# A change to a kernel

A Trainium2 kernel in Tile for eight cores. Each change is traced through the code before it is run; then its result is given, and at the end why.

## The inputs

From the reference program:

~~~python
kernel_name = 'mk_seq_preln_d1_jaxref_r4_5ad24f'
_drawn_inputs = setup_float32
def setup_float32(seed: int=0):
    np.random.seed(seed)
    _w = jnp.asarray
    def _L0_attn_setup():
        import jax, jax.numpy as jnp
        import numpy as np
        EMB = 256
        HEADS = 16
        key = jax.random.key(0)
        ks = jax.random.split(key, 6)
        s = 1.0 / np.sqrt(EMB)
        x = jax.random.normal(ks[0], (2, 512, EMB), dtype=jnp.float32)
        Wk = jax.random.normal(ks[1], (EMB, EMB), dtype=jnp.float32) * s
        Wq = jax.random.normal(ks[2], (EMB, EMB), dtype=jnp.float32) * s
        Wv = jax.random.normal(ks[3], (EMB, EMB), dtype=jnp.float32) * s
        Wo = jax.random.normal(ks[4], (EMB, EMB), dtype=jnp.float32) * s
        bo = jax.random.normal(ks[5], (EMB,), dtype=jnp.float32) * s
        return {'x': x, 'Wk': Wk, 'Wq': Wq, 'Wv': Wv, 'Wo': Wo, 'bo': bo}
    _L0_attn_in = _L0_attn_setup()
    def _L0_ffn_setup():
        import jax, jax.numpy as jnp
        import numpy as np
        B, T, D = (4, 512, 256)
        H, DH, E, SEL = (8, 64, 5, 2)
        def _topk_mask(logits, k):
            _, idx = jax.lax.top_k(logits, k)
            return jnp.sum(jax.nn.one_hot(idx, logits.shape[-1], dtype=logits.dtype), axis=-2)
        key = jax.random.key(0)
        ks = jax.random.split(key, 7)
        s = 0.02
        x = jax.random.normal(ks[0], (B, T, D), dtype=jnp.float32)
        Wq = jax.random.normal(ks[1], (D, H * DH), dtype=jnp.float32) * s
        Wk = jax.random.normal(ks[2], (D, H * DH), dtype=jnp.float32) * s
        Ws = jax.random.normal(ks[3], (D, H * E), dtype=jnp.float32) * s
        Wd = jax.random.normal(ks[4], (D, H * E), dtype=jnp.float32) * s
        Wv = jax.random.normal(ks[5], (E, D, DH), dtype=jnp.float32) * s
        Wo = jax.random.normal(ks[6], (E, DH, D), dtype=jnp.float32) * s
        return {'x': x, 'Wq': Wq, 'Wk': Wk, 'Ws': Ws, 'Wd': Wd, 'Wv': Wv, 'Wo': Wo}
    _L0_ffn_in = _L0_ffn_setup()
    _d = {'L0_attn_x': _L0_attn_in['x'], 'L0_attn_Wk': _L0_attn_in['Wk'], 'L0_attn_Wq': _L0_attn_in['Wq'], 'L0_attn_Wv': _L0_attn_in['Wv'], 'L0_attn_Wo': _L0_attn_in['Wo'], 'L0_attn_bo': _L0_attn_in['bo'], 'L0_ffn_Wq': _L0_ffn_in['Wq'], 'L0_ffn_Wk': _L0_ffn_in['Wk'], 'L0_ffn_Ws': _L0_ffn_in['Ws'], 'L0_ffn_Wd': _L0_ffn_in['Wd'], 'L0_ffn_Wv': _L0_ffn_in['Wv'], 'L0_ffn_Wo': _L0_ffn_in['Wo']}
    _x0 = _d['L0_attn_x']
    _d['L0_attn_x'] = jax.random.normal(jax.random.fold_in(jax.random.key(0), 1), (32, 512, 256), dtype=_x0.dtype)
    del _x0
    return _d
def setup_float32(seed=0):
    import zlib
    import numpy as np
    out = dict(_drawn_inputs(seed))
    spreads = {}
    factors = {'L0_attn_Wk': 2.908,
     'L0_attn_Wq': 2.859,
     'L0_ffn_Wq': 8.0,
     'L0_ffn_Wk': 8.0,
     'L0_ffn_Ws': 6.204,
     'L0_ffn_Wd': 5.668,
     'L0_ffn_Wv': 2.857,
     'L0_ffn_Wo': 2.765}
    for name, (base, spread) in spreads.items():
        noise = np.random.default_rng([zlib.crc32(name.encode()), seed]).standard_normal(out[name].shape)
        drawn = base * np.exp(spread * noise) if base else spread * noise
        out[name] = jnp.asarray(drawn.astype(out[name].dtype))
    for name, factor in factors.items():
        out[name] = (out[name] * factor).astype(out[name].dtype)
    return out
def setup_inputs():
    return {k: jnp.asarray(v).astype(jnp.bfloat16) for k, v in setup_float32(0).items()}
~~~

## The kernel

This version passes the check below. Lines that stand in the diff are not repeated here, as marked.

~~~python
import concourse.tile as tile
import concourse.bass as bass
from concourse import mybir
from concourse.masks import make_identity
dt = mybir.dt
A = mybir.AluOpType
F = mybir.ActivationFunctionType
AX = mybir.AxisListType
BF = dt.bfloat16
FP = dt.float32
HF = dt.float16
NB = 4
def input_shard_spec():
    return {"L0_attn_x": (("core_a", "core_b", "hbm"), None, None)}
def kernel(tc, ins, outs):
    nc = tc.nc
    x = ins["L0_attn_x"]
    out = outs[0]
    eps_ln = 1e-5
    from contextlib import ExitStack
    with ExitStack() as es:
        cst = es.enter_context(tc.sbuf_pool(name="cst", bufs=1))
        b2 = es.enter_context(tc.sbuf_pool(name="b2", bufs=2))
        b3 = es.enter_context(tc.sbuf_pool(name="b3", bufs=3))
        x4 = es.enter_context(tc.sbuf_pool(name="x4", bufs=4))
        pp = es.enter_context(tc.sbuf_pool(name="pp", bufs=8))
        psS = es.enter_context(tc.psum_pool(name="psS", bufs=3))
        psM = es.enter_context(tc.psum_pool(name="psM", bufs=2))
        xt = [cst.tile([128, 4, 256], BF, name=f"x{b}") for b in range(NB)]
        for b in range(1):
            nc.sync.dma_start(out=xt[b][:], in_=x[b].rearrange("(p t) d -> p t d", t=4))
        ident = cst.tile([128, 128], BF, name="ident")
        make_identity(nc, ident[:])
        identh = cst.tile([128, 128], HF, name="identh")
        wnat = {}
        for i, n in enumerate(["Wk", "Wq", "Wv", "Wo"]):
            wnat[n] = cst.tile([128, 2, 256], BF, name=f"nat{n}")
            eng = nc.scalar if i % 2 == 0 else nc.sync
            eng.dma_start(out=wnat[n][:], in_=ins["L0_attn_" + n][:].rearrange("(c p) i -> p c i", p=128))
        for b in range(1, NB):
            nc.sync.dma_start(out=xt[b][:], in_=x[b].rearrange("(p t) d -> p t d", t=4))
        bo = cst.tile([128, 256], BF, name="bo")
        nc.sync.dma_start(out=bo[:], in_=ins["L0_attn_bo"][:].unsqueeze(0).broadcast_to([128, 256]))
        wq2 = cst.tile([128, 2, 512], BF, name="wq2")
        nc.sync.dma_start(out=wq2[:], in_=ins["L0_ffn_Wq"][:].rearrange("(c p) n -> p c n", p=128))
        wk2 = cst.tile([128, 2, 512], BF, name="wk2")
        nc.sync.dma_start(out=wk2[:], in_=ins["L0_ffn_Wk"][:].rearrange("(c p) n -> p c n", p=128))
        wvg = cst.tile([128, 2, 400], BF, name="wvg")
        for c in range(2):
            nc.sync.dma_start(out=wvg[:, c, 0:320].rearrange("p (e k) -> p e k", e=5),
                              in_=ins["L0_ffn_Wv"][:, 128 * c:128 * c + 128, :].rearrange("e p k -> p e k"))
        nc.sync.dma_start(out=wvg[:, :, 320:360], in_=ins["L0_ffn_Ws"][:].rearrange("(c p) n -> p c n", p=128))
        nc.sync.dma_start(out=wvg[:, :, 360:400], in_=ins["L0_ffn_Wd"][:].rearrange("(c p) n -> p c n", p=128))
        wo2 = cst.tile([128, 3, 256], BF, name="wo2")
        nc.gpsimd.memset(wo2[:, 2, :], 0.0)
        wo2f = ins["L0_ffn_Wo"][:].rearrange("e k d -> (e k) d")
        nc.sync.dma_start(out=wo2[:, 0:2, :], in_=wo2f[0:256, :].rearrange("(c p) d -> p c d", p=128))
        nc.sync.dma_start(out=wo2[0:64, 2, :], in_=wo2f[256:320, :])
        mhalf = cst.tile([128, 4], FP, name="mhalf")
        nc.gpsimd.memset(mhalf[:], -0.5)
        V1 = [cst.tile([128, 4, 336], HF, name=f"V1_{i}") for i in range(2)]
        V2 = [cst.tile([128, 4, 8, 66], HF, name=f"V2_{i}") for i in range(3)]
        for i in range(2):
            nc.gpsimd.memset(V1[i][:, :, 0:288].rearrange("p t (h d) -> p t h d", d=18)[:, :, :, 16:18], 1.0)
            nc.gpsimd.memset(V1[i][:, :, 288:336], 1.0)
        for i in range(3):
            nc.gpsimd.memset(V2[i][:, :, :, 64:66], 1.0)
        R1 = cst.tile([128, NB, 64], FP, name="R1")
        R2 = cst.tile([128, NB, 32], FP, name="R2")
# ... lines 70 to 95 stand in the diff
            for k in range(2):
                for t in range(n):
                    nc.tensor.transpose(tp[:, k, 128 * t:128 * t + 128], src[t][:, 128 * k:128 * k + 128], identh[:])
            d = b2.tile([128, 2, 128 * n], HF, name=name)
            with hp():
                nc.vector.tensor_copy(d[:], tp[:])
            return d
        def prep_first():
            def evac(eng, dst, src):
                if eng is nc.scalar:
                    nc.scalar.activation(dst, src, F.Copy)
                else:
                    eng.tensor_copy(dst, src)
            def wtrans(n, eng):
                tp = psM.tile([128, 2, 256], BF, name="m")
                for c in range(2):
                    for k in range(2):
                        nc.tensor.transpose(tp[:, k, 128 * c:128 * c + 128], wnat[n][:, c, 128 * k:128 * k + 128], ident[:])
                t = cst.tile([128, 2, 256], BF, name=f"wT{n}")
                evac(eng, t[:], tp[:])
                wT[n] = t
            src = [xt[0][:, t, :] for t in range(4)]
            bs = b3.tile([128, 4, 6], FP, name="bs4")
            mv = b3.tile([128, 4, 2], FP, name="mv4")
            for t in range(4):
                nc.vector.bn_stats(bs[:, t, :], src[t])
            for t in range(4):
                nc.vector.bn_aggr(mv[:, t, :], bs[:, t, :])
            ve = b3.tile([128, 4], FP, name="ve4")
            nc.vector.tensor_scalar(ve[:], mv[:, :, 1], eps_ln, None, A.add)
            rs = b3.tile([128, 4], FP, name="rs4")
            nc.gpsimd.tensor_tensor(rs[:], ve[:], mhalf[:], A.pow)
            wtrans("Wk", nc.scalar)
            wtrans("Wq", nc.scalar)
            nc.vector.tensor_copy(identh[:], ident[:])
            for par in range(2):
                nc.vector.tensor_reduce(pmask[:, par:par + 1], ident[:].rearrange("p (s two d) -> p s two d", two=2, d=16)[:, :, par, :], AX.XY, A.add)
            wtrans("Wv", nc.scalar)
            wtrans("Wo", nc.scalar)
            nm = b3.tile([128, 4], FP, name="nm4")
            nc.vector.scalar_tensor_tensor(nm[:], mv[:, :, 0], -1.0, rs[:], A.mult, A.mult)
            xn = b2.tile([128, 4, 256], HF, name="xn4")
            for t in range(4):
                nc.vector.tensor_scalar(xn[:, t, :], src[t], rs[:, t:t + 1], nm[:, t:t + 1], A.mult, A.add)
            tp = [psS.tile([128, 512], HF, name="S") for _ in range(2)]
            for t in range(4):
                for k in range(2):
                    nc.tensor.transpose(tp[k][:, 128 * t:128 * t + 128], xn[:, t, 128 * k:128 * k + 128], identh[:])
            xT = b2.tile([128, 2, 512], HF, name="xT1")
            evac(nc.vector, xT[:, 0, :], tp[0][:])
            evac(nc.scalar, xT[:, 1, :], tp[1][:])
            qT = b2.tile([128, 2, 512], HF, name="q1T")
            kT = b2.tile([128, 2, 2, 512], HF, name="k1T")
            for c in range(2):
                kd = b2.tile([128, 512], HF, name="kd")
                for w, dst, eng in (("Wk", kd[:], nc.vector), ("Wq", qT[:, c, :], nc.scalar)):
                    ps = psM.tile([128, 512], FP, name="m")
                    for k in range(2):
                        nc.tensor.matmul(ps[:], wT[w][:, k, 128 * c:128 * c + 128], xT[:, k, :], start=(k == 0), stop=(k == 1))
                    evac(eng, dst, ps[:])
                for par in range(2):
                    nc.vector.tensor_scalar(kT[:, c, par, :], kd[:], pmask[:, par:par + 1], None, A.mult)
            st[0].update(q1=qT, k1=kT)
            return xT
        def prep_first_v(xT):
            resid(0)
            for tp in range(2):
                ps = psM.tile([128, 2, 256], FP, name="m")
                for j in range(2):
                    t = 2 * tp + j
                    for k in range(2):
                        nc.tensor.matmul(ps[:, j, :], xT[:, k, 128 * t:128 * t + 128], wT["Wv"][:, k, :], start=(k == 0), stop=(k == 1))
                with hp():
                    nc.vector.tensor_copy(V1[0][:, 2 * tp:2 * tp + 2, 0:288].rearrange("p t (h d) -> p t h d", d=18)[:, :, :, 0:16], ps[:].rearrange("p t (h d) -> p t h d", d=16))
                yield 0.55, 0.6, 0
        def proj(w, xT, j, dst):
            ps = psM.tile([128, 512], FP, name="m")
            for k in range(2):
                nc.tensor.matmul(ps[:], w[:, k, 128 * j:128 * j + 128], xT[:, k, :], start=(k == 0), stop=(k == 1))
# ... lines 175 to 182 stand in the diff
            kT = b2.tile([128, 2, 2, 512], HF, name="k1T")
            for c in range(2):
# ... lines 185 to 192 stand in the diff
                for j in range(2):
                    t = 2 * c + j
                    for k in range(2):
                        nc.tensor.matmul(ps[:, j, :], xT[:, k, 128 * t:128 * t + 128], wT["Wv"][:, k, :], start=(k == 0), stop=(k == 1))
                with hp():
                    nc.vector.tensor_copy(V1[b % 2][:, 2 * c:2 * c + 2, 0:288].rearrange("p t (h d) -> p t h d", d=18)[:, :, :, 0:16], ps[:].rearrange("p t (h d) -> p t h d", d=16))
                yield 0.55, 0.6, 0
            st[b].update(q1=qT, k1=kT)
            resid(b)
# ... lines 202 to 212 stand in the diff
            yield 0.3, 0.35, 1
            ps = psM.tile([128, 2, 256], FP, name="m")
            for j in range(2):
                for k in range(2):
                    nc.tensor.matmul(ps[:, j, :], oT[:, k, 128 * j:128 * j + 128], wT["Wo"][:, k, :], start=(k == 0), stop=(k == 1))
# ... lines 218 to 224 stand in the diff
            xv = b2.tile([128, 2, 320], HF, name="xv")
            gl = b2.tile([128, 2, 16, 5], FP, name="gl")
            for j in range(2):
                ps = psM.tile([128, 400], FP, name="m")
                for k in range(2):
                    nc.tensor.matmul(ps[:], xT[:, k, 128 * j:128 * j + 128], wvg[:, k, :], start=(k == 0), stop=(k == 1))
                with hp():
# ... lines 232 to 305 stand in the diff
                for k in range(3):
# ... lines 307 to 321 stand in the diff
            if b == NB - 1:
                dst, sem = every3[half], cc.sems[NB - 1 + half]
                cc.remote_dma_broadcast_einops(dst[:], y[:, t0:t1 + 1, :].rearrange("p t d -> p (t d)"), remote_sem=sem, repeat="R p f -> S p R f")
                yield 0, 0, 3
                cc.wait_inc(sem, 16, acquire=[dst[:]])
                nc.sync.dma_start(out=ov[:, :, t0:t1 + 1, :], in_=dst[:].rearrange("p r (t d) -> p r t d", t=2))
            elif half == 1:
                cc.remote_dma_broadcast_einops(every[b][:], y[:].rearrange("p t d -> p (t d)"), remote_sem=cc.sems[b], repeat="R p f -> S R p f")
                yield 0, 0, 4
                cc.wait_inc(cc.sems[b], 16, acquire=[every[b][:]])
                nc.sync.dma_start(out=out[:].rearrange("(r b) (p t) d -> b r p (t d)", b=NB, t=4)[b], in_=every[b][:])
        class A1:
            def __init__(self, b, c, par, qt):
                self.b, self.c, self.par, self.qt = b, c, par, qt
            def S(self):
                b, c, par, qt = self.b, self.c, self.par, self.qt
                if "O1" not in st[b]:
                    st[b]["O1"] = b2.tile([128, 4, 256], HF, name="O1")
                qT, kT = st[b]["q1"], st[b]["k1"]
                S = [psS.tile([128, 2, 4, 128], FP, name="S") for _ in range(2)]
                for kt in range(4):
                    for s in range(4):
                        nc.tensor.matmul(S[s // 2][:, s % 2, kt, :], kT[32 * s:32 * s + 32, c, par, 128 * kt:128 * kt + 128],
                                         qT[32 * s:32 * s + 32, c, 128 * qt:128 * qt + 128], start=True, stop=True)
# ... lines 346 to 352 stand in the diff
                for s in range(4):
                    h = 8 * self.c + 2 * s + self.par
                    for kt in range(4):
                        nc.tensor.matmul(acc[:, self.qt % 2, s, :], self.P[s // 2][:, s % 2, kt, :], V1[b % 2][:, kt, 18 * h:18 * h + 64],
                                         start=(kt == 0), stop=(kt == 3))
            def PV(self, prev):
                if self.qt % 2 == 0:
                    return 0
                b, c, par, qt = self.b, self.c, self.par, self.qt
                acc = psM.tile([128, 2, 4, 64], FP, name="m")
                prev.pv(acc)
                self.pv(acc)
                o = ((c * 2 + par) * 2 + qt // 2) * 8
                r = R1[:, b, o:o + 8].rearrange("p (t s) -> p t s", t=2)
                dst = st[b]["O1"][:, qt - 1:qt + 1, 128 * c:128 * c + 128].rearrange("p t (s two d) -> p t s two d", two=2, d=16)[:, :, :, par, :]
                with hp():
                    nc.vector.reciprocal(r, acc[:, :, :, 16])
                    nc.vector.tensor_tensor(dst, acc[:, :, :, 0:16], r.unsqueeze(3).broadcast_to([128, 2, 4, 16]), A.mult)
                return 1.0
        class A2:
            def __init__(self, b, qh, p):
                self.b, self.qh, self.p = b, qh, p
            def S(self):
                b, qh, p = self.b, self.qh, self.p
                if "O2" not in st[b]:
                    st[b]["O2"] = b2.tile([128, 4, 8, 64], HF, name="O2")
                    st[b]["y"] = b2.tile([128, 4, 256], BF, name="y")
                qk2 = st[b]["qk2"]
                self.P = []
                for kh in range(2):
                    S = psS.tile([128, 2, 2, 256], FP, name="S")
                    for k in range(2):
                        for h in range(2):
                            kt = 2 * kh + k
                            nc.tensor.matmul(S[:, h, k, :], qk2[64 * h:64 * h + 64, p, 1, 128 * kt:128 * kt + 128],
                                             qk2[64 * h:64 * h + 64, p, 0, 256 * qh:256 * qh + 256], start=True, stop=True)
                    pt = pp.tile([128, 2, 2, 256], BF, name="P")
                    nc.scalar.activation(pt[:], S[:], F.Exp, scale=0.125)
                    self.P.append(pt)
            def PV(self, prev):
                b, qh, p, P = self.b, self.qh, self.p, self.P
                o = (qh * 4 + p) * 4
                acc = psM.tile([128, 2, 2, 65], FP, name="m")
                for h in range(2):
                    for j in range(2):
                        for kt in range(4):
                            nc.tensor.matmul(acc[:, j, h, :], P[kt // 2][:, h, kt % 2, 128 * j:128 * j + 128], V2[b % 3][:, kt, 2 * p + h, 0:65],
                                             start=(kt == 0), stop=(kt == 3))
                r = R2[:, b, o:o + 4].rearrange("p (t s) -> p t s", t=2)
                with hp():
                    nc.vector.reciprocal(r, acc[:, :, :, 64])
                    nc.vector.tensor_tensor(st[b]["O2"][:, 2 * qh:2 * qh + 2, 2 * p:2 * p + 2, :], acc[:, :, :, 0:64],
                                            r.unsqueeze(3).broadcast_to([128, 2, 2, 64]), A.mult)
        a1 = lambda b: [("a1", b, A1(b, c, par, qt)) for qh in range(2) for c in range(2) for par in range(2) for qt in (2 * qh, 2 * qh + 1)]
# ... lines 407 to 424 stand in the diff
                    r = next(th[1])
                    if r == "next":
                        fins.pop(0)
# ... lines 428 to 435 stand in the diff
                    done.add(th[0])
# ... lines 437 to 488 stand in the diff
~~~

## The check

Each version is built for the chip and then run in the instruction-level simulator with its race detector on. The run must end, and the outputs must be finite and agree with the reference within bounds. A version can fail by a data race, a semaphore race, a deadlock, NaN or inf, wrong values, a read of memory that it has not written, or a refusal by the build. The simulator fills memory that was never written with NaN and refuses most reads of bytes that still belong to an earlier tile. Tile gives a tile its slot at its first write; tiles of one tag take their slots in the order in which the code first writes them, while other ready work may be reordered; a deadlock over slots is found when the kernel is built.

## Change 1, to the kernel above

~~~diff
--- before.py
+++ after.py
@@ -70,26 +70,44 @@
         wT = {}
         pmask = cst.tile([128, 2], FP, name="pmask")
         st = [dict() for _ in range(NB)]
-        hp = lambda: tc.high_priority(offset=4000)
-        last_exp = [None]
-        def ln_apply(src, n, eng, prio):
+        from contextlib import nullcontext
+        hp = nullcontext
+        queue = {"D": [], "P": []}
+        order = [0]
+        def later(eng, chain, cost, fn, deadline=1000, ready=0):
+            order[0] += 1
+            queue[eng].append((deadline, order[0], chain, ready, cost, fn))
+            queue[eng].sort(key=lambda q: q[:2])
+        def pop(eng, now):
+            seen = set()
+            for q in queue[eng]:
+                if q[2] not in seen and q[3] <= now:
+                    queue[eng].remove(q)
+                    q[5]()
+                    return q[4]
+                seen.add(q[2])
+            return 0
+        def pending(chain):
+            return any(q[2] == chain for e in "DP" for q in queue[e])
+        def flush(chain):
+            for e in "DP":
+                for q in [q for q in queue[e] if q[2] == chain]:
+                    queue[e].remove(q)
+                    q[5]()
+        def ln_apply(src, n):
+            bs = b3.tile([128, n, 6], FP, name=f"bs{n}")
+            mv = b3.tile([128, n, 2], FP, name=f"mv{n}")
+            for t in range(n):
+                nc.vector.bn_stats(bs[:, t, :], src[t])
+            for t in range(n):
+                nc.vector.bn_aggr(mv[:, t, :], bs[:, t, :])
+            ve = b3.tile([128, n], FP, name=f"ve{n}")
+            nc.vector.tensor_scalar(ve[:], mv[:, :, 1], eps_ln, None, A.add)
+            rs = b3.tile([128, n], FP, name=f"rs{n}")
+            nc.gpsimd.tensor_tensor(rs[:], ve[:], mhalf[:, 0:n], A.pow)
             xn = b2.tile([128, n, 256], HF, name=f"xn{n}")
-            with tc.high_priority(offset=prio):
-                bs = b3.tile([128, n, 6], FP, name=f"bs{n}")
-                mv = b3.tile([128, n, 2], FP, name=f"mv{n}")
-                for t in range(n):
-                    ins = nc.vector.bn_stats(bs[:, t, :], src[t])
-                    if t == 0 and prio == 0:
-                        tc.add_manual_dep(ins.ins, last_exp[0].ins.name, mybir.DependencyInfo(mybir.DependencyClass.NoSync, mybir.DependencyReason.DATA), reason="pace")
-                    nc.vector.bn_aggr(mv[:, t, :], bs[:, t, :])
-                ve = b3.tile([128, n], FP, name=f"ve{n}")
-                nc.vector.tensor_scalar(ve[:], mv[:, :, 1], eps_ln, None, A.add)
-                rs = b3.tile([128, n], FP, name=f"rs{n}")
-                nc.gpsimd.tensor_tensor(rs[:], ve[:], mhalf[:, 0:n], A.pow)
-                nm = b3.tile([128, n], FP, name=f"nm{n}")
-                nc.vector.scalar_tensor_tensor(nm[:], mv[:, :, 0], -1.0, rs[:], A.mult, A.mult)
-                for t in range(n):
-                    eng.tensor_scalar(xn[:, t, :], src[t], rs[:, t:t + 1], nm[:, t:t + 1], A.mult, A.add)
+            for t in range(n):
+                nc.gpsimd.tensor_scalar(xn[:, t, :], src[t], mv[:, t, 0:1], rs[:, t:t + 1], A.subtract, A.mult)
             return xn
         def transpose_all(src, n, name):
             tp = psM.tile([128, 2, 128 * n], HF, name="m")
@@ -175,8 +193,8 @@
             with hp():
                 nc.vector.tensor_copy(dst, ps[:])
         def prep1(b):
-            xn = ln_apply([xt[b][:, t, :] for t in range(4)], 4, nc.gpsimd, 0)
-            yield 0, 1.6, 4
+            xn = ln_apply([xt[b][:, t, :] for t in range(4)], 4)
+            yield 0, 1.8, 4
             xT = transpose_all([xn[:, t, :] for t in range(4)], 4, "xT1")
             yield 0.6, 0.65, 1
             qT = b2.tile([128, 2, 512], HF, name="q1T")
@@ -185,8 +203,8 @@
                 kd = b2.tile([128, 512], HF, name="kd")
                 proj(wT["Wk"], xT, c, kd[:])
                 for par in range(2):
-                    nc.vector.tensor_scalar(kT[:, c, par, :], kd[:], pmask[:, par:par + 1], None, A.mult)
-                yield 0.55, 1.2, 0
+                    later("D", ("k", b), 0.27, lambda c=c, par=par, kd=kd: nc.vector.tensor_scalar(kT[:, c, par, :], kd[:], pmask[:, par:par + 1], None, A.mult), need[("p", b)])
+                yield 0.55, 0.6, 0
                 proj(wT["Wq"], xT, c, qT[:, c, :])
                 yield 0.55, 0.6, 0
                 ps = psM.tile([128, 2, 256], FP, name="m")
@@ -202,11 +220,12 @@
         def resid(b):
             st[b]["x2"] = x4.tile([128, 4, 256], FP, name="x2")
             for hf in range(2):
-                nc.gpsimd.tensor_tensor(st[b]["x2"][:, 2 * hf:2 * hf + 2, :], xt[b][:, 2 * hf:2 * hf + 2, :], bo[:].unsqueeze(1).broadcast_to([128, 2, 256]), A.add)
+                later("P", ("r", b), 1.1, lambda hf=hf: nc.gpsimd.tensor_tensor(st[b]["x2"][:, 2 * hf:2 * hf + 2, :], xt[b][:, 2 * hf:2 * hf + 2, :], bo[:].unsqueeze(1).broadcast_to([128, 2, 256]), A.add))
         def mid(b, hf):
             O1 = st[b]["O1"]
             ts = (2 * hf, 2 * hf + 1)
             if hf == 0:
+                flush(("r", b))
                 st[b]["mo"] = b3.tile([128, 4, 40, 2], HF, name="mo")
             x2, mo = st[b]["x2"], st[b]["mo"]
             oT = transpose_all([O1[:, t, :] for t in ts], 2, "oT")
@@ -218,7 +237,7 @@
             with hp():
                 nc.vector.tensor_tensor(x2[:, ts[0]:ts[1] + 1, :], ps[:], x2[:, ts[0]:ts[1] + 1, :], A.add)
             yield 0.8, 0.6, 0
-            xn = ln_apply([x2[:, t, :] for t in ts], 2, nc.gpsimd, 4000)
+            xn = ln_apply([x2[:, t, :] for t in ts], 2)
             yield 0, 1.0, 4
             xT = transpose_all([xn[:, j, :] for j in range(2)], 2, "xT2")
             yield 0.3, 0.35, 1
@@ -232,74 +251,92 @@
                     nc.vector.tensor_copy(gl[:, j, :, :], ps[:, 320:400].rearrange("p (g e) -> p g e", e=5))
                     nc.vector.tensor_scalar(xv[:, j, :], ps[:, 0:320], 0.5, None, A.mult)
                 yield 0.45, 0.55, 0
+            yield 0, 0, 1
             glf = gl[:].rearrange("p t g e -> p (t g) e")
             th = b2.tile([128, 2, 40], FP, name="th")
             nc.scalar.activation(th[:], gl[:, :, 0:8, :], F.Tanh, scale=0.5)
             m1 = b2.tile([128, 32], FP, name="m1")
-            nc.vector.tensor_reduce(m1[:], glf, AX.X, A.max)
             eq = b2.tile([128, 32, 5], FP, name="eq")
             m1b = m1[:].unsqueeze(2).broadcast_to([128, 32, 5])
-            nc.vector.tensor_tensor(eq[:], glf, m1b, A.is_equal)
-            nc.vector.scalar_tensor_tensor(eq[:], eq[:], -1e30, glf, A.mult, A.add)
-            nc.vector.tensor_reduce(m1[:], eq[:], AX.X, A.max)
             msk = b2.tile([128, 2, 80], HF, name="msk")
-            nc.vector.tensor_tensor(msk[:].rearrange("p t (g e) -> p (t g) e", e=5), glf, m1b, A.is_ge)
             wv = b2.tile([128, 2, 40, 2], HF, name="wv")
-            for j in range(2):
-                nc.vector.scalar_tensor_tensor(wv[:, j, :, :], th[:, j, :].unsqueeze(2).broadcast_to([128, 40, 2]), 1.0,
-                                               msk[:, j, 0:40].unsqueeze(2).broadcast_to([128, 40, 2]), A.add, A.mult)
-            yield 0, 1.5, 0
+            ch, dl = ("v", b, hf), need[("m", b, hf)]
+            def top_a():
+                nc.vector.tensor_reduce(m1[:], glf, AX.X, A.max)
+                nc.vector.tensor_tensor(eq[:], glf, m1b, A.is_equal)
+            def top_b():
+                nc.vector.scalar_tensor_tensor(eq[:], eq[:], -1e30, glf, A.mult, A.add)
+                nc.vector.tensor_reduce(m1[:], eq[:], AX.X, A.max)
+            def top_c():
+                nc.vector.tensor_tensor(msk[:].rearrange("p t (g e) -> p (t g) e", e=5), glf, m1b, A.is_ge)
+                for j in range(2):
+                    nc.vector.scalar_tensor_tensor(wv[:, j, :, :], th[:, j, :].unsqueeze(2).broadcast_to([128, 40, 2]), 1.0,
+                                                   msk[:, j, 0:40].unsqueeze(2).broadcast_to([128, 40, 2]), A.add, A.mult)
+            later("D", ch, 0.5, top_a, dl)
+            later("D", ch, 0.5, top_b, dl)
+            later("D", ch, 0.55, top_c, dl)
             if hf == 0:
                 st[b]["qk2"] = b3.tile([128, 4, 2, 512], HF, name="qk2")
             qk2 = st[b]["qk2"]
             def vtile(j):
-                pr = b3.tile([128, 2624], HF, name="PR")[:, 0:2560].rearrange("p (h e k) -> p h e k", h=8, e=5)
-                moe_prod(pr, xv[:, j, :].rearrange("p (e k) -> p e k", e=5).unsqueeze(1).broadcast_to([128, 8, 5, 64]), wv[:, j, :, :])
-                s1 = b2.tile([128, 8, 2, 64], HF, name="s1")
-                for hh in range(2):
-                    nc.gpsimd.tensor_tensor(s1[:, 4 * hh:4 * hh + 4], pr[:, 4 * hh:4 * hh + 4, 0:2, :], pr[:, 4 * hh:4 * hh + 4, 2:4, :], A.add)
-                s2 = b2.tile([128, 8, 64], HF, name="s2")
-                nc.gpsimd.tensor_tensor(s2[:], s1[:, :, 0, :], s1[:, :, 1, :], A.add)
-                nc.gpsimd.tensor_tensor(V2[b % 3][:, ts[j], :, 0:64], s2[:], pr[:, :, 4, :], A.add)
+                t = {}
+                def alloc():
+                    t["pr"] = b3.tile([128, 2624], HF, name="PR")[:, 0:2560].rearrange("p (h e k) -> p h e k", h=8, e=5)
+                def adds():
+                    pr = t["pr"]
+                    s1 = b2.tile([128, 8, 2, 64], HF, name="s1")
+                    s2 = b2.tile([128, 8, 64], HF, name="s2")
+                    for hh in range(2):
+                        later("P", ch, 1.1, lambda hh=hh: nc.gpsimd.tensor_tensor(s1[:, 4 * hh:4 * hh + 4], pr[:, 4 * hh:4 * hh + 4, 0:2, :], pr[:, 4 * hh:4 * hh + 4, 2:4, :], A.add), dl)
+                    later("P", ch, 1.1, lambda: nc.gpsimd.tensor_tensor(s2[:], s1[:, :, 0, :], s1[:, :, 1, :], A.add), dl)
+                    later("P", ch, 1.1, lambda: nc.gpsimd.tensor_tensor(V2[b % 3][:, ts[j], :, 0:64], s2[:], pr[:, :, 4, :], A.add), dl)
+                moe_prod(lambda: t["pr"], lambda: xv[:, j, :].rearrange("p (e k) -> p e k", e=5).unsqueeze(1).broadcast_to([128, 8, 5, 64]), lambda: wv[:, j, :, :],
+                         ch, dl, alloc, adds)
             vtile(0)
-            yield 0, 1.5, 0
+            vtile(1)
+            later("D", ch, 0.16, lambda: nc.vector.tensor_copy(mo[:, ts[0]:ts[1] + 1], msk[:, :, 40:80].unsqueeze(3).broadcast_to([128, 2, 40, 2])), dl)
             for p in range(4):
-                if p == 1:
-                    vtile(1)
-                    yield 0, 1.5, 0
                 ps = psM.tile([128, 2, 256], FP, name="m")
                 for i, w in enumerate((wq2, wk2)):
                     for k in range(2):
                         nc.tensor.matmul(ps[:, i, :], w[:, k, 128 * p:128 * p + 128], xT[:, k, :], start=(k == 0), stop=(k == 1))
-                with hp():
-                    nc.vector.tensor_copy(qk2[:, p, :, 256 * hf:256 * hf + 256], ps[:])
+                nc.vector.tensor_copy(qk2[:, p, :, 256 * hf:256 * hf + 256], ps[:])
                 yield 0.55, 0.6, 0
-            nc.vector.tensor_copy(mo[:, ts[0]:ts[1] + 1], msk[:, :, 40:80].unsqueeze(3).broadcast_to([128, 2, 40, 2]))
-            yield 0, 0.2, 0
-        def moe_prod(pr, a, w):
-            for eng, h0, h1 in ((nc.vector, 0, 3), (nc.vector, 3, 6), (nc.vector, 6, 8)):
-                eng.tensor_tensor(pr[:, h0:h1].rearrange("p h e (a b) -> p h e a b", b=2),
-                                  a[:, h0:h1].rearrange("p h e (a b) -> p h e a b", b=2),
-                                  w[:, 5 * h0:5 * h1].rearrange("p (h e) b -> p h e b", e=5).unsqueeze(3).broadcast_to([128, h1 - h0, 5, 32, 2]), A.mult)
+        def moe_prod(pr, a, w, chain, deadline, before, after):
+            def piece(h0, h1):
+                if h0 == 0:
+                    before()
+                nc.vector.tensor_tensor(pr()[:, h0:h1].rearrange("p h e (a b) -> p h e a b", b=2),
+                                        a()[:, h0:h1].rearrange("p h e (a b) -> p h e a b", b=2),
+                                        w()[:, 5 * h0:5 * h1].rearrange("p (h e) b -> p h e b", e=5).unsqueeze(3).broadcast_to([128, h1 - h0, 5, 32, 2]), A.mult)
+                if h1 == 8:
+                    after()
+            for h0, h1, c in ((0, 3, 0.57), (3, 6, 0.57), (6, 8, 0.4)):
+                later("D", chain, c, lambda h0=h0, h1=h1: piece(h0, h1), deadline)
         def fin(b, cc, half, pool_add):
             O2, mo, x2, y = st[b]["O2"], st[b]["mo"], st[b]["x2"], st[b]["y"]
-            src = {}
+            src, t_ = {}, {}
+            ch = ("f", b, half)
+            flush(("v", b, half))
             def prod(t):
-                pr = b3.tile([128, 2624], HF, name="PR")
-                nc.gpsimd.memset(pr[:, 2560:2624], 0.0)
-                moe_prod(pr[:, 0:2560].rearrange("p (h e k) -> p h e k", h=8, e=5), O2[:, t, :, :].unsqueeze(2).broadcast_to([128, 8, 5, 64]), mo[:, t, :, :])
-                src[t] = pr
-                if pool_add:
-                    ss = b2.tile([128, 1344], HF, name="SS")
-                    nc.gpsimd.memset(ss[:, 1280:1344], 0.0)
-                    nc.gpsimd.tensor_tensor(ss[:, 0:1280], pr[:, 0:1280], pr[:, 1280:2560], A.add)
-                    src[t] = ss
+                def alloc():
+                    pr = src[t] = t_[t] = b3.tile([128, 2624], HF, name="PR")
+                    nc.gpsimd.memset(pr[:, 2560:2624], 0.0)
+                def after():
+                    if pool_add:
+                        pr = src[t]
+                        ss = b2.tile([128, 1344], HF, name="SS")
+                        src[t] = ss
+                        nc.gpsimd.memset(ss[:, 1280:1344], 0.0)
+                        for hh in range(2):
+                            later("P", ch, 1.3, lambda hh=hh: nc.gpsimd.tensor_tensor(ss[:, 640 * hh:640 * hh + 640], pr[:, 640 * hh:640 * hh + 640], pr[:, 1280 + 640 * hh:1280 + 640 * hh + 640], A.add))
+                moe_prod(lambda: t_[t][:, 0:2560].rearrange("p (h e k) -> p h e k", h=8, e=5), lambda: O2[:, t, :, :].unsqueeze(2).broadcast_to([128, 8, 5, 64]),
+                         lambda: mo[:, t, :, :], ch, now[0] + 16, alloc, after)
             nh = 4 if pool_add else 8
             t0, t1 = 2 * half, 2 * half + 1
             prod(t0)
-            yield 0, 1.6, 0
             prod(t1)
-            yield 0, 1.6, 4 if pool_add else 1
+            yield "wait", ch, 2 if pool_add else 0
             uts = {}
             for t in (t0, t1):
                 tp = psM.tile([128, 3, 128], FP, name="m")
@@ -307,15 +344,13 @@
                     for h in range(nh):
                         nc.tensor.matmul(tp[:, k, :], src[t][:, 320 * h + 128 * k:320 * h + 128 * k + 128], identh[:], start=(h == 0), stop=(h == nh - 1))
                 uT = uts[t] = b3.tile([128, 3, 128], HF, name="uT")
-                with hp():
-                    nc.vector.tensor_copy(uT[:], tp[:])
+                nc.vector.tensor_copy(uT[:], tp[:])
                 yield 0.07 * 3 * nh, 0.5, 1
             ps = psM.tile([128, 2, 256], FP, name="m")
             for t in (t0, t1):
                 for k in range(3):
                     nc.tensor.matmul(ps[:, t - t0, :], uts[t][:, k, :], wo2[:, k, :], start=(k == 0), stop=(k == 2))
-            with hp():
-                nc.vector.tensor_tensor(y[:, t0:t1 + 1, :], ps[:], x2[:, t0:t1 + 1, :], A.add)
+            nc.vector.tensor_tensor(y[:, t0:t1 + 1, :], ps[:], x2[:, t0:t1 + 1, :], A.add)
             yield 0.8, 0.6, 0
             yield "next"
             ov = out[:].rearrange("(r b) (p t) d -> b p r t d", b=NB, t=4)[b]
@@ -346,7 +381,7 @@
                 self.P = []
                 for i in range(2):
                     p = pp.tile([128, 2, 4, 128], BF, name="P")
-                    last_exp[0] = nc.scalar.activation(p[:], S[i][:], F.Exp, scale=1.0 / 16.0)
+                    nc.scalar.activation(p[:], S[i][:], F.Exp, scale=1.0 / 16.0)
                     self.P.append(p)
             def pv(self, acc):
                 b = self.b
@@ -407,18 +442,18 @@
         a2 = lambda b: [("a2", b, A2(b, qh, p)) for qh in range(2) for p in range(4)]
         phases = a1(0) + a1(1) + a2(0) + a1(2) + a1(3) + a2(1) + a2(2) + a2(3)
         LAG = 2
+        now = [0]
+        need = {}
+        for i, (kind, b, ph) in enumerate(phases):
+            for key in ([("p", b)] if kind == "a1" else [("m", b, 0), ("m", b, 1)]):
+                need.setdefault(key, i if kind == "a1" else i - 4)
         every = [nc.dram_tensor(f"ev{b}", [8, 128, 1024], BF) for b in range(NB - 1)]
         every3 = [cst.tile([128, 8, 512], BF, name=f"ev3_{i}") for i in range(2)]
         with tc.collective(replica_groups=[list(range(8))], shared_outs=[e[:] for e in every + every3], sems=NB + 1) as cc:
             threads = []
             done = set()
-            now = 0
-            need = {}
-            for i, (kind, b, ph) in enumerate(phases):
-                for key in ([("p", b)] if kind == "a1" else [("m", b, 0), ("m", b, 1)]):
-                    need.setdefault(key, i if kind == "a1" else i - 4)
             def start(key, gen, delay):
-                threads.append([key, gen, now + delay, need.get(key, now + 20)])
+                threads.append([key, gen, now[0] + delay, need.get(key, now[0] + 20), None, 0])
                 threads.sort(key=lambda t: t[3])
             def step(th):
                 try:
@@ -428,8 +463,11 @@
                         if fins:
                             start(*fins[0])
                         return 0, 0
+                    if r[0] == "wait":
+                        th[4], th[5] = r[1], r[2]
+                        return 0, 0
                     pe, dve, delay = r
-                    th[2] = now + delay
+                    th[2] = now[0] + delay
                     return pe, dve
                 except StopIteration:
                     threads.remove(th)
@@ -437,52 +475,80 @@
                     if th[0] == ("p", 0):
                         start(("p", 1), prep1(1), 3)
                     return 0, 0
+            def ready(th):
+                if th[4] is not None:
+                    if pending(th[4]):
+                        return False
+                    th[4], th[2] = None, now[0] + th[5]
+                return th[2] <= now[0]
             fins = []
             a2done = set()
-            credit = [0.0, 0.0]
+            credit = {"E": 0.0, "D": 0.0, "P": 0.0}
             def aux():
-                while credit[0] > 0 and credit[1] > 0:
+                while credit["E"] > 0 and credit["D"] > 0:
                     for th in threads:
-                        if th[2] <= now:
+                        if ready(th):
                             pe, dve = step(th)
-                            credit[0] -= pe
-                            credit[1] -= dve
+                            credit["E"] -= pe
+                            credit["D"] -= dve
+                            if dve:
+                                credit["D"] -= pop("D", now[0])
                             break
                     else:
-                        return
+                        break
+                for e in "DP":
+                    while credit[e] > 0:
+                        c = pop(e, now[0])
+                        if not c:
+                            break
+                        credit[e] -= c
             def drain(key):
                 while key not in done:
-                    step([t for t in threads if t[0] == key][0])
-            with tc.manual_schedule():
+                    th = [t for t in threads if t[0] == key][0]
+                    if th[4] is not None:
+                        flush(th[4])
+                        th[4] = None
+                    step(th)
+            with tc.manual_schedule(engines={mybir.EngineType.PE, mybir.EngineType.Activation, mybir.EngineType.DVE, mybir.EngineType.Pool}):
                 xT0 = prep_first()
-            with tc.manual_schedule(engines={mybir.EngineType.PE, mybir.EngineType.Activation}):
                 start(("p", 0), prep_first_v(xT0), 0)
                 n = len(phases)
                 for i in range(n + LAG):
-                    now = i
-                    credit[0] = min(credit[0], 0.3) + 0.95
-                    credit[1] = min(credit[1], 0.6) + 2.1
+                    now[0] = i
+                    credit["E"] = min(credit["E"], 0.3) + 0.95
+                    credit["D"] = min(credit["D"], 0.6) + 1.9
+                    credit["P"] = min(credit["P"], 0.6) + 1.9
                     if i < n:
                         kind, b, ph = phases[i]
                         for key in ([("p", b)][:b] if kind == "a1" else [("m", b, 0), ("m", b, 1)]):
                             drain(key)
+                        if kind == "a1":
+                            flush(("k", b))
                         ph.S()
                     j = i - LAG
                     if i == 1:
                         drain(("p", 0))
                     if j >= 0:
                         kind, b, ph = phases[j]
+                        if kind == "a2":
+                            for hf in range(2):
+                                flush(("v", b, hf))
+                        credit["D"] -= pop("D", now[0])
                         ph.PV(phases[j - 1][2] if j else None)
-                        credit[1] -= 0.2 if kind == "a1" else 0.4
+                        credit["D"] -= 0.2 if kind == "a1" else 0.4
+                        credit["D"] -= pop("D", now[0])
                         if kind == "a1" and ph.qt % 2 == 1 and ph.c == 1 and ph.par == 1:
                             start(("m", b, ph.qt // 2), mid(b, ph.qt // 2), 1)
                             if ph.qt == 3 and b < 2:
                                 start(("p", b + 2), prep1(b + 2), 1)
                         if kind == "a2" and ph.p == 3:
-                            a2done.add((b, ph.qh))
                             fins.append((("f", b, ph.qh), fin(b, cc, ph.qh, b < 3), 1))
                             if len(fins) == 1:
                                 start(*fins[0])
                     aux()
                 while threads:
-                    step(threads[0])
+                    th = threads[0]
+                    if th[4] is not None:
+                        flush(th[4])
+                        th[4] = None
+                    step(th)
~~~

### Trace

1. Diff, hunk by hunk.
 - Lines 70-95: `hp` becomes `nullcontext`. Two Python queues, "D" (DVE) and "P" (Pool), get `later`, `pop`, `pending` and `flush`. `ln_apply` becomes subtract-then-mult on Pool.
 - `prep1`: the `kT` masks are deferred in chain `("k", b)`.
 - `resid`: its adds are deferred in `("r", b)` at deadline 1000.
 - `mid`: top-2, products and Pool adds are deferred in `("v", b, hf)`. Tags `m1`, `eq`, `msk`, `wv`, `xv`, `gl`, `PR`, `s1`, `s2`.
 - `fin`: products are deferred in `("f", b, half)`. Its Pool adds go at deadline 1000. It yields `"wait"`. Tags `PR`, `SS`, `uT`.
 - Driver: `manual_schedule` now also names DVE and Pool; credits, flushes and `now[0]` change.

2. Is the new normalisation legal and equal? `nc.gpsimd.tensor_scalar(xn, src, mv[:, t, 0:1], rs[:, t:t+1], subtract, mult)` has SBUF operands only, with two FP scalars. (x-mean)*rs equals x*rs + (-mean*rs). `nm` is no longer read here. Closed.

3. Do names exist before use? `need` is filled before `start`, so `need[("p", b)]` and `need[("m", b, hf)]` resolve. `now` is a list made before any `fin` runs. `t["pr"]` is set by `before()` at h0 == 0, ahead of the other pieces of its chain, and `src[t]` becomes `ss` in `after()`, ahead of the transposes behind `"wait"`. All are written first.

4. Can a deferred value be read early? Phase S of b drains `("p", b)` and then runs `flush(("k", b))`, so `kT` is written first. `mid(b, 0)` flushes `("r", b)`. A2 PV flushes both `("v", b, hf)` before reading `V2`. `fin` flushes its own `v` before using `mo`. In `flush`, the D loop runs first, and Pool adds queued by it are then picked up under "P". Data order holds.

5. The remaining question is slots. DVE is now in written order, so a DVE first write that needs a slot whose last DVE reader is written later can never proceed. Phase numbers: a1(0) 0-15, a1(1) 16-31, a2(0) 32-39, a1(2) 40-55, a1(3) 56-71, a2(1) 72-79, a2(2) 80-87, a2(3) 88-95. PV of phase j is written at i = j+2.

6. `kd`, two slots. `prep1(2)` starts near i=18 and its masks have deadline 40. `prep1(3)` starts at 34 and reaches its first `kd` near 39, after LN delay 4 and transpose delay 1. By 34 the v(0) chains are flushed, so the deadline-40 masks head the queue, with two pops per PV. First trip closes.

7. `gl`/`xv`, two slots. `mid(1,0)` starts at 26 and writes `gl` near 33. It needs `mid(0,0)`'s chain of 10 pops, queued near 18 at deadline 28. `mid(1,1)` writes near 41, after the flush at i=34. `mid(2,0)` starts at 50 and writes near 57, needing v(1,0) at deadline 68; by estimate it is popped. No certain failure.

8. `PR`, three slots, read by deferred Pool adds. The fourth `PR` could be written before the first one's adds are. A product write on DVE can wait while Pool goes on, but `nc.gpsimd.memset(pr[:, 2560:2624], 0.0)` is a Pool first write and would block Pool's own later add. Between vtile 0 and the next tile but two lie at least several pops, against about 1.7 adds an iteration. Possible, not shown.

9. `O2`, two slots: b=0 and 2 share one, b=1 and 3 the other. `st[3]["O2"]` is first written by DVE in PV of phase 88, at i=90. The last readers of `st[1]["O2"]` are the DVE products of `fin(1, half=1)`. Are these written before i=90? No line flushes `("f", 1, 1)` or drains that fin before the PV; the loop flushes only `("k", b)` and `("v", b, hf)`.

10. Timing of `fin(1,0)`. Phase 75 is qh=0, p=3, so it starts at i=77 with delay 1. Its products carry deadline about 94. `fin(1,1)` joins `fins` at i=81, but starts only after `fin(1,0)` yields `"next"`.

11. With no competition: products queued at 78, done at 79-80; four Pool adds of 1.3 at 1.9 an iteration, done about 80-81; `"wait"` clears about 81; delay 2 gives 83; `uT` steps at 83 and 84; the y step at 85; `"next"`; `fin(1,1)` at 86; six pops, done about 88. That leaves about two iterations.

12. Competition. `mid(3,0)` starts at 66 (PV of phase 63 is at i=65): LN gap 71, `gl` 72-73, chain queued about 74 at deadline 84. Its 10 D pops run to about 77-78, beside its four `qk2` steps and the early steps of `mid(3,1)`. Its eight Pool adds (8.8) begin about 76-77 and end about 81-82. They precede `fin(1,0)`'s adds, which have deadline 1000.

13. `fin(1,0)`'s adds then need about three iterations, 82 to 85. `mid(3,1)` starts at 74 and queues its chain about 82, so its adds at deadline 84 overtake what remains. `"wait"` clears at 84-85 or later. Then delay 2 gives 86-87, `uT` 87 and 88, y 89, `"next"`, and `fin(1,1)` starts at 90 or later. At i=90 PV is written before `aux()`, so the `O2` first write comes ahead of the products reading the old tile.

14. Could DVE let the products go first? The changed `manual_schedule(engines=...)` names DVE, which fixes its order; formerly only PE and Activation were named and DVE could move. The products also sit in a thread not yet stepped. The cycle is: O2(3) write, slot release of O2(1), `fin(1,1)` products, DVE order behind that write. Credits are estimated, so a miss by about two iterations is likely rather than certain.

15. Others: `SS` and `uT` turn over between successive fins after the transposes are written. PSUM `m` tiles are evacuated in the same step, and the S and m banks are unchanged. `s1` and `s2` are written and read on Pool in chain order.

16. Forecast: values and operands hold. The leading fault is a slot cycle on `O2` at phase 88, found when the kernel is built; the `PR` memset is second. If the queues run about two iterations faster than estimated, the version passes.

Verdict before the run: it deadlocks (chance of passing: 36 in 100).

### Result

The version deadlocked.

~~~text
concourse.bass_interp.DeadlockException: Deadlock detected!
Tile SS_5020 (needed by I-5021, InstMemset from kernel.py::330) is waiting for a slot of tag 'SS' (without tag= or offset=, a tile's tag is its name) of pool 'b2' (bufs=2); all of that tag's slots are held by SS_4527, SS_4576.
Tile O2_4726 (needed by I-4844, InstTensorTensor from kernel.py::439) is waiting for a slot of tag 'O2' (without tag= or offset=, a tile's tag is its name) of pool 'b2' (bufs=2); all of that tag's slots are held by O2_3993, O2_4359.
Tile m_4878 (needed by I-4879, InstMatmult from kernel.py::345) is waiting for a slot of tag 'm' (without tag= or offset=, a tile's tag is its name) of pool 'psM' (bufs=2); all of that tag's slots are held by m_4826, m_4859.
If the tiles on a line above must be live at the same time, raise bufs= for their tag or give some of them another tag.
Core 0, ins I-4876, InstReciprocal from kernel.py::438 deadlocked waiting for instruction I-4844, InstTensorTensor from kernel.py::439 to start in instruction I-4876
Core 0, ins I-4877, InstTensorTensor from kernel.py::439 deadlocked waiting for instruction I-4876, InstReciprocal from kernel.py::438 to complete in instruction I-4877
Core 0, ins I-4880, InstMatmult from kernel.py::345 deadlocked waiting for instruction I-4879, InstMatmult from kernel.py::345 to start in instruction I-4880
Core 0, ins I-4881, InstMatmult from kernel.py::345 deadlocked waiting for instruction I-4880, InstMatmult from kernel.py::345 to start in instruction I-4881
Core 0, ins I-4885, InstMatmult from kernel.py::345 deadlocked waiting for instruction I-4882, InstMatmult fr
~~~

## Trying a fix

Steps 9 and 14 found it: `I-4844` is phase 88's first write of `O2_4726`, while `O2_3993` belongs to b=1 and `O2_4359` to b=2. `SS_5020` and `m_4878` wait behind it. A third `O2` slot, in `b3`, cures it without changing the written order.

~~~diff
--- before.py
+++ after.py
@@ -411,5 +411,5 @@
                 b, qh, p = self.b, self.qh, self.p
                 if "O2" not in st[b]:
-                    st[b]["O2"] = b2.tile([128, 4, 8, 64], HF, name="O2")
+                    st[b]["O2"] = b3.tile([128, 4, 8, 64], HF, name="O2")
                     st[b]["y"] = b2.tile([128, 4, 256], BF, name="y")
                 qk2 = st[b]["qk2"]
~~~

With three slots, `O2` of b=3 follows b=0, whose fins are written long before i=90. Both `v` chains of b=3 are flushed before that write, and later fins turn over `PR`, `SS`, `uT` and `y` after their readers. The cost is 4096 bytes a partition, from about 203008 to 207104, against about 212992 usable. Space and faults behind phase 88 are the remaining risks, both modest. Chance of passing: 83 in 100.

The patched version passed the check.

The run confirms that a third slot for `O2` is enough: `SS`, `m` and `y` keep two slots each. The patch cures the fault and adds no order between engines. It gives up 4096 bytes a partition and no part of the change. The pass shows that the total fits, not the exact sums of the forecast; the patched version was not run on a chip.

## Why change 1 failed

The rule, from the check and the message: a tile gets its slot at its first write, and a reader that frees the slot may not sit behind that write in a fixed order. The kernel before this change also had two `O2` slots, but its main loop's `engines` set named only PE and Activation, so the products on DVE could be ordered ahead of the write.

On a chip. The build stops while the instructions are being ordered, so no program exists and nothing reaches a chip.

The trace in hindsight. The forecast was right. Step 9 decided it: `O2` with two slots, and no line forcing the products of `fin(1,1)` before i=90. Step 14 holds as well.

One timing was off. Step 13 has "`uT` 87 and 88, y 89", but the transpose I-4879 is written after I-4877. Ids 4845 to 4858 are the 14 of one S phase and 4859 to 4877 the PV of phase 89, so the transposes fall at i=91. Step 14's "a miss by about two iterations" is likewise short, as `fin(1,0)` had not reached `"next"`.

Step 15 is right that the transposes that read `SS` are written before its next tile. They could not run for want of an `m` slot, so the message lists `SS` as a follow-on, and the patched version passes with `SS` still at two slots.

The `PR` doubt of step 8 does not appear in the message, and the patched version still has those lines. Steps 11 to 13 rested on credit estimates.

To carry over. When a change fixes an engine's order that the scheduler could choose before, or defers readers on an engine whose order is fixed, check for each tag whether the write that needs a slot is written before the readers that free it, as with `O2` at phase 88.
